# A change to a kernel

A Trainium2 kernel in Tile for eight cores. Each change is traced through the code before it is run; then its result is given, and at the end why.

## The inputs

From the reference program:

~~~python
kernel_name = 'mk_sandwich_d1_jaxref_r8_31ab17'
~~~

The reference program's inputs, by name, type and shape, before any split over the cores:

~~~text
L0_attn_x: bfloat16 [8, 256, 256]
L0_attn_w_qkv: bfloat16 [3072, 256]
L0_attn_w_o: bfloat16 [256, 2048]
L0_attn_qn_g: bfloat16 [128]
L0_attn_qn_b: bfloat16 [128]
L0_attn_kn_g: bfloat16 [128]
L0_attn_kn_b: bfloat16 [128]
L0_ffn_gate_w: bfloat16 [8, 256]
L0_ffn_w_gate: bfloat16 [8, 256, 176]
L0_ffn_w_up: bfloat16 [8, 256, 176]
L0_ffn_w_down: bfloat16 [8, 176, 256]
L0_ffn_shgate_w: bfloat16 [256]
L0_ffn_shw_gate: bfloat16 [256, 352]
L0_ffn_shw_up: bfloat16 [256, 352]
L0_ffn_shw_down: bfloat16 [352, 256]
~~~

## The kernel

This version passes the check below. Lines that stand in the diff are not repeated here, as marked.

~~~python
import numpy as np
import ml_dtypes
import concourse.bass as bass
import concourse.tile as tile
from concourse import mybir
from concourse.libnrt import PhysicalAddress, get_dma_mask_from_physical, logical_to_physical_core_id
BF = mybir.dt.bfloat16
HF = mybir.dt.float16
F32 = mybir.dt.float32
I32 = mybir.dt.int32
ACT = mybir.ActivationFunctionType
OP = mybir.AluOpType
AX = mybir.AxisListType
E, HE, HS = 8, 176, 352
NEH = 14
EPS = 1e-5
MAGIC = float(0x5F3759DF - (1 << 22))
def input_shard_spec():
    return {"L0_attn_x": (("core_a", "core_b", "hbm"), None, None)}
def _constants():
    eye = np.eye(128, dtype=np.float32)
    cen = eye - 1.0 / 128
    R = np.zeros((128, 128), np.float32)
    for d in range(64):
        R[d, d + 64] = -1.0
        R[d + 64, d] = 1.0
    inv = 1.0 / (1000000.0 ** (np.arange(0, 128, 2, dtype=np.float32) / 128))
    fr = np.outer(np.arange(256, dtype=np.float32), inv)
    cos = np.concatenate([np.cos(fr), np.cos(fr)], 1).T
    sin = np.concatenate([np.sin(fr), np.sin(fr)], 1).T
    i = np.arange(128)
# ... lines 32 to 38 stand in the diff
            sel[n // HE, n] = 1.0
        elif n < E * HE + HS:
            sel[8, n] = 1.0
    return pack.astype(np.float16), packb.astype(ml_dtypes.bfloat16), sel.astype(ml_dtypes.bfloat16)
def _send_to_rank0(tc, cc, slots, src, sem):
    total = 0
    for arm in tc.SwitchCoreId([mybir.EngineType.Pool], n=_arms()):
        rank = arm.logical % 8
        lg0 = arm.logical - rank
        p0 = logical_to_physical_core_id(lg0, arm.node_id_4, trn_type="TRN2")
        mask = get_dma_mask_from_physical(arm.pa.phys, p0)
        pa = PhysicalAddress.from_phys(p0)
        cc.remote_dma(
            slots[:, rank], src, remote_sem=sem, pid=pa.pnc, routing_id=pa.rid, dma_engine_mask=mask
        )
        total += bin(mask).count("1")
    return total
def kernel(tc, ins, outs):
    nc = tc.nc
    x_d = ins["L0_attn_x"]
    wqkv_d = ins["L0_attn_w_qkv"]
    wo_d = ins["L0_attn_w_o"]
    out_d = outs[0]
    pack_np, packb_np, sel_np = _constants()
    pack_d = nc.inline_tensor(pack_np, name="cpack")
    packb_d = nc.inline_tensor(packb_np, name="cpackb")
    sel_d = nc.inline_tensor(sel_np, name="csel")
    with (
        tc.sbuf_pool(name="const", bufs=1) as cp,
        tc.sbuf_pool(name="work", bufs=2) as wp,
        tc.psum_pool(name="psum", bufs=1) as pp,
    ):
        nc.scalar.preload_act_table_set("natural_log_exp_and_others")
        x_sb = cp.tile([128, 2, 256], BF, name="x_sb")
        for n in range(2):
            nc.sync.dma_start(out=x_sb[:, n], in_=x_d[0, n * 128:(n + 1) * 128, :])
        packa = cp.tile([128, 256], HF, name="packa")
        nc.scalar.dma_start(out=packa[:], in_=pack_d[:, 0:256])
# ... lines 77 to 84 stand in the diff
        vrow = cp.tile([4, 128], BF, name="vrow")
        for i, n in enumerate(("qn_g", "qn_b", "kn_g", "kn_b")):
            nc.gpsimd.dma_start(out=vrow[i:i + 1, :], in_=ins["L0_attn_" + n][:].unsqueeze(0))
        nc.scalar.dma_start(out=packb[:], in_=packb_d[:, :])
        nc.scalar.dma_start(out=packc[:], in_=pack_d[:, 256:1152])
        nc.sync.dma_start(out=w_nat[:, 0:4], in_=wv[:, 0:4])
        w_vT = cp.tile([128, 2, 512], BF, name="w_vT")
        nc.sync.dma_start(out=w_vT[:], in_=wqkv_d[2560:3072, :], transpose=True)
        nc.sync.dma_start(out=w_nat[:, 4:8], in_=wv[:, 4:8])
        nc.sync.dma_start(out=w_nat[:, 8:16], in_=wv[:, 8:16])
        w_oT = cp.tile([128, 16, 256], BF, name="w_oT")
        nc.sync.dma_start(out=w_oT[:], in_=wo_d[:, :], transpose=True)
        gw = cp.tile([128, 256], BF, name="gw")
        nc.gpsimd.memset(gw[:], 0.0)
        nc.sync.dma_start(out=gw[0:8, :], in_=ins["L0_ffn_gate_w"][:, :])
        nc.sync.dma_start(out=gw[8:9, :], in_=ins["L0_ffn_shgate_w"][:].unsqueeze(0))
        sel = cp.tile([128, NEH * 128], BF, name="sel")
        nc.sync.dma_start(out=sel[:], in_=sel_d[:, :])
        wg = cp.tile([128, 2, NEH * 128], BF, name="wg")
        wu = cp.tile([128, 2, NEH * 128], BF, name="wu")
        wd = cp.tile([128, NEH, 256], BF, name="wd")
        for w, a, b in ((wg, "w_gate", "shw_gate"), (wu, "w_up", "shw_up")):
            nc.gpsimd.memset(w[:, :, 1760:1792], 0.0)
            for c in range(2):
                nc.sync.dma_start(
                    out=w[:, c, 0:1408].rearrange("p (e h) -> p e h", e=8),
                    in_=ins["L0_ffn_" + a][:, c * 128:(c + 1) * 128, :].rearrange("e p h -> p e h"),
                )
            nc.sync.dma_start(
                out=w[:, :, 1408:1760], in_=ins["L0_ffn_" + b][:, :].rearrange("(c p) h -> p c h", p=128)
            )
        nc.gpsimd.memset(wd[:, 13, :], 0.0)
        nc.sync.dma_start(
            out=wd[:, 0:11, :],
            in_=ins["L0_ffn_w_down"][:, :, :].rearrange("e h d -> (e h) d").rearrange("(n p) d -> p n d", p=128),
        )
        shd = ins["L0_ffn_shw_down"]
        nc.sync.dma_start(out=wd[:, 11:13, :], in_=shd[0:256, :].rearrange("(n p) d -> p n d", p=128))
        nc.sync.dma_start(out=wd[0:96, 13, :], in_=shd[256:352, :])
        cbs = []
        for n in range(2):
            cb = cp.tile([128, 128], BF, name=f"cb{n}")
            nc.gpsimd.memset(cb[:], 0.0)
            cbs.append(cb)
        def mm(shape=(128, 512), dt=F32, tag="mm", bufs=2):
            return pp.tile(list(shape), dt, tag=tag, bufs=bufs, name=tag)
        def lnconst(val, name):
            t = cp.tile([128, 1], F32, name=name)
            nc.vector.memset(t[:], val)
# ... lines 134 to 178 stand in the diff
                    nc.tensor.matmul(
# ... lines 180 to 190 stand in the diff
                for hc in range(2):
                    nc.tensor.matmul(
                        ps[:, j], wT[:, hc, (h0 + j) * 128:(h0 + j + 1) * 128], xT[:, hc, n * 128:(n + 1) * 128],
# ... lines 194 to 250 stand in the diff
                    nc.tensor.matmul(
# ... lines 252 to 446 stand in the diff
        ) as cc:
            tot = []
            for n in range(2):
                cc.remote_dma_broadcast_einops(
                    every[n][:], o_sb[n][:], remote_sem=cc.sems[n], repeat="R p f -> S p R f"
                )
            for n in range(2):
                cc.wait_inc(cc.sems[n], 16, acquire=[every[n][:]])
        for n in range(2):
            nc.sync.dma_start(
                out=out_d[:, n * 128:(n + 1) * 128, :].rearrange("r p h -> p r h"), in_=every[n][:]
            )
~~~

## The check

Each version is built for the chip and then run in the instruction-level simulator with its race detector on. The run must end, and the outputs must be finite and agree with the reference within bounds. A version can fail by a data race, a semaphore race, a deadlock, NaN or inf, wrong values, a read of memory that it has not written, or a refusal by the build. The simulator fills memory that was never written with NaN and refuses most reads of bytes that still belong to an earlier tile. Tile gives a tile its slot at its first write; tiles of one tag take their slots in the order in which the code first writes them, while other ready work may be reordered; a deadlock over slots is found when the kernel is built. The race detector takes semaphore waits and drains, with what follows from them, as order. Queue order serves between TensorE's matmuls and transposes, except in the row-tile case below; on another engine it does not order a compute instruction's write after an earlier compute instruction's read, whatever the distance. It also counts as data races, when nothing orders them, two engines on one PSUM bank and 32-partition quadrant, reads included; two matmuls from different row tiles of one tiling mode into one bank and quadrant; and two Pool instructions in which different Q7 cores both read or both write the same 16 partitions, the cores being counted from each operand's start partition. A wait on an engine's compute instruction covers its earlier compute instructions. Most reads of SBUF or PSUM bytes last written under another tensor's name are refused, padding included.

## Change 1, to the kernel above

~~~diff
--- before.py
+++ after.py
@@ -32,7 +32,7 @@
     mask = np.where(i[None, :] > i[:, None], -1e30, 0.0).astype(np.float32)
     ones = np.full((128, 128), 1.0 / 128, np.float32)
     pack = np.concatenate([eye, cen, R.T, R, ones, cos, sin], 1)
-    packb = np.concatenate([eye, mask], 1)
+    packb = np.concatenate([eye, np.zeros_like(mask), mask], 1)
     sel = np.zeros((128, NEH * 128), np.float32)
     for n in range(NEH * 128):
         if n < E * HE:
@@ -77,8 +77,8 @@
         ident, cen = packa[:, 0:128], packa[:, 128:256]
         packc = cp.tile([128, 896], HF, name="packc")
         RT, R, ones = (packc[:, i * 128:(i + 1) * 128] for i in range(3))
-        packb = cp.tile([128, 256], BF, name="packb")
-        identb, mask = packb[:, 0:128], packb[:, 128:256]
+        packb = cp.tile([128, 384], BF, name="packb")
+        identb, mask = packb[:, 0:128], packb[:, 128:384]
         w_nat = cp.tile([128, 20, 256], BF, name="w_nat")
         wv = wqkv_d[:, :].rearrange("(b p) h -> p b h", p=128)
         nc.sync.dma_start(out=w_nat[:, 16:20], in_=wv[:, 16:20])
@@ -134,45 +134,63 @@
             return t
         eps_t = lnconst(EPS, "eps_t")
         lnD_t = lnconst(-0.5 * float(np.log(128.0)), "lnD_t")
-        def ln_stats(src, tag):
+        def ln_stats(src, tag, res):
             st = wp.tile([128, 6], F32, name=tag + "st")
             mv = wp.tile([128, 2], F32, name=tag + "mv")
+            h = wp.tile([128, 1], F32, name=tag + "h")
+            y = wp.tile([128, 1], F32, name=tag + "y")
+            a = wp.tile([128, 1], F32, name=tag + "a")
+            res += [mv[:, 0:1], y[:]]
             nc.vector.bn_stats(out=st[:], in_=src)
+            yield
             nc.vector.bn_aggr(out=mv[:], in_=st[:])
-            h = wp.tile([128, 1], F32, name=tag + "h")
+            yield
             nc.vector.tensor_scalar(
                 out=h[:], in0=mv[:, 1:2], scalar1=EPS, scalar2=0.5, op0=OP.add, op1=OP.mult
             )
-            y = wp.tile([128, 1], F32, name=tag + "y")
+            yield
             nc.vector.tensor_scalar(
                 out=y[:].bitcast(I32), in0=h[:].bitcast(I32), scalar1=-0.5, scalar2=MAGIC, op0=OP.mult, op1=OP.add
             )
-            a = wp.tile([128, 1], F32, name=tag + "a")
+            yield
             for _ in range(2):
                 nc.vector.scalar_tensor_tensor(
                     out=a[:], in0=y[:], scalar=h[:], in1=y[:], op0=OP.mult, op1=OP.mult
                 )
+                yield
                 nc.vector.scalar_tensor_tensor(
                     out=y[:], in0=a[:], scalar=1.5, in1=y[:], op0=OP.subtract, op1=OP.mult
                 )
-            return mv[:, 0:1], y[:]
-        def normalise(out, src, mean, rstd):
+                yield
+        def normalise(out, src, res):
             nc.vector.tensor_scalar(
-                out=out, in0=src, scalar1=mean, scalar2=rstd, op0=OP.subtract, op1=OP.mult
-            )
-        def transposed(yT, y, n):
+                out=out, in0=src, scalar1=res[0], scalar2=res[1], op0=OP.subtract, op1=OP.mult
+            )
+        def run(*gens):
+            gens = list(gens)
+            while gens:
+                for g in list(gens):
+                    if next(g, "end") == "end":
+                        gens.remove(g)
+        background = []
+        def tick(k=1):
+            for _ in range(k):
+                while background and next(background[0], "end") == "end":
+                    background.pop(0)
+        xT = cp.tile([128, 2, 256], HF, name="xT")
+        xn = [cp.tile([128, 256], HF, name=f"xn{n}") for n in range(2)]
+        def x_norm(n):
+            res = []
+            yield from ln_stats(x_sb[:, n], f"x{n}", res)
+            normalise(xn[n][:], x_sb[:, n], res)
+            yield
+        def transposed(yT, y, n, copy):
             ps = mm((128, 2, 128), HF, "T", 1)
             for c in range(2):
                 nc.tensor.transpose(ps[:, c], y[:, c * 128:(c + 1) * 128], ident)
-            nc.vector.tensor_copy(yT[:, :, n * 128:(n + 1) * 128], ps[:])
-        xT = cp.tile([128, 2, 256], HF, name="xT")
-        for n in range(2):
-            mean, rstd = ln_stats(x_sb[:, n], f"x{n}")
-            y = wp.tile([128, 256], HF, name="xn")
-            normalise(y[:], x_sb[:, n], mean, rstd)
-            transposed(xT, y, n)
+            copy(yT[:, :, n * 128:(n + 1) * 128], ps[:])
         wT = cp.tile([128, 2, 20 * 128], HF, name="wT")
-        def prep_w(b0):
+        def prep_w(b0, copies):
             for hc in range(2):
                 ps = mm()
                 for j in range(4):
@@ -180,11 +198,7 @@
                         ps[:, j * 128:(j + 1) * 128], w_nat[:, b0 + j, hc * 128:(hc + 1) * 128], cen,
                         start=True, stop=True,
                     )
-                dst = wT[:, hc, b0 * 128:(b0 + 4) * 128]
-                if hc == 0:
-                    nc.scalar.copy(dst, ps[:])
-                else:
-                    nc.vector.tensor_copy(dst, ps[:])
+                copies[hc](wT[:, hc, b0 * 128:(b0 + 4) * 128], ps[:])
         def project4(h0, n):
             ps = mm((128, 4, 128))
             for j in range(4):
@@ -194,57 +208,74 @@
                         start=hc == 0, stop=hc == 1,
                     )
             return ps
-        prep_w(16)
-        psv = mm((128, 4), BF, "sm", 1)
-        nc.tensor.transpose(psv[:], vrow[:], identb[0:4, 0:4])
-        vecf = cp.tile([128, 4], F32, name="vecf")
-        nc.vector.tensor_copy(vecf[:], psv[:])
-        AB = {}
+        AB = {nm: cp.tile([128, 2, 256], HF, name="AB" + nm) for nm in "qk"}
         cT = cp.tile([128, 2, 256], HF, name="cT")
-        psc = mm((128, 2, 256), F32, "S", 3)
-        cs = packc[:, 384:896].rearrange("p (a t) -> p a t", a=2)
-        for i, nm in enumerate("qk"):
-            t = cp.tile([128, 2, 256], HF, name="AB" + nm)
-            bb = wp.tile([128, 2, 256], HF, name="bb")
-            nc.vector.tensor_scalar_mul(t[:], cs, vecf[:, 2 * i:2 * i + 1])
-            nc.vector.tensor_scalar_mul(bb[:], cs, vecf[:, 2 * i + 1:2 * i + 2])
-            AB[nm] = t
-            nc.tensor.matmul(psc[:, i], ident, bb[:, 0], start=True, stop=False)
-            nc.tensor.matmul(psc[:, i], RT, bb[:, 1], start=False, stop=True)
-        nc.scalar.copy(cT[:], psc[:])
+        def tables():
+            psv = mm((128, 4), BF, "sm", 1)
+            nc.tensor.transpose(psv[:], vrow[:], identb[0:4, 0:4])
+            vecf = cp.tile([128, 4], F32, name="vecf")
+            nc.scalar.copy(vecf[:], psv[:])
+            psc = mm((128, 2, 256), F32, "S", 3)
+            cs = packc[:, 384:896].rearrange("p (a t) -> p a t", a=2)
+            bbs = []
+            def table(out, col):
+                nc.gpsimd.tensor_scalar(
+                    out=out, in0=cs, scalar1=vecf[:, col:col + 1], scalar2=1.0, op0=OP.mult, op1=OP.mult
+                )
+            table(AB["k"][:], 2)
+            for i, nm in ((1, "k"), (0, "q")):
+                bb = cp.tile([128, 2, 256], HF, name="bb" + nm)
+                table(bb[:], 2 * i + 1)
+                bbs.append((i, bb))
+            table(AB["q"][:], 0)
+            for i, bb in bbs:
+                nc.tensor.matmul(psc[:, i], ident, bb[:, 0], start=True, stop=False)
+                nc.tensor.matmul(psc[:, i], RT, bb[:, 1], start=False, stop=True)
+            nc.scalar.copy(cT[:], psc[:])
         kO = cp.tile([128, 2, 4, 256], HF, name="kO")
         def keys(n):
             ts = slice(n * 128, (n + 1) * 128)
             ps = project4(16, n)
             sq = wp.tile([128, 4, 128], BF, name="ksq")
-            nc.scalar.activation(out=sq[:], in_=ps[:], func=ACT.Square)
-            pv = mm((128, 4, 128), F32, "S", 3)
-            nc.tensor.matmul(pv[:], ones, sq[:], start=True, stop=True)
             rb = wp.tile([128, 4, 128], F32, name="krb")
-            nc.scalar.activation(out=rb[:], in_=pv[:], func=ACT.Ln, bias=eps_t[:])
             rbb = wp.tile([128, 4, 128], HF, name="krbb")
-            nc.scalar.activation(out=rbb[:], in_=rb[:], func=ACT.Exp, scale=-0.5)
             kn = wp.tile([128, 4, 128], HF, name="kn")
-            nc.vector.tensor_tensor(out=kn[:], in0=ps[:], in1=rbb[:], op=OP.mult)
             kt = wp.tile([128, 2, 4, 128], HF, name="kt")
-            for a in range(2):
+            hv = [slice(0, 2), slice(2, 4)]
+            for s in hv:
+                nc.scalar.activation(out=sq[:, s], in_=ps[:, s], func=ACT.Square)
+            yield
+            pvs = []
+            for s in hv:
+                pv = mm((128, 2, 128), F32, "S", 3)
+                nc.tensor.matmul(pv[:], ones, sq[:, s], start=True, stop=True)
+                pvs.append(pv)
+            for s, pv in zip(hv, pvs):
+                nc.scalar.activation(out=rb[:, s], in_=pv[:], func=ACT.Ln, bias=eps_t[:])
+                nc.scalar.activation(out=rbb[:, s], in_=rb[:, s], func=ACT.Exp, scale=-0.5)
+            yield
+            for s in hv:
+                nc.vector.tensor_tensor(out=kn[:, s], in0=ps[:, s], in1=rbb[:, s], op=OP.mult)
                 nc.vector.tensor_tensor(
-                    out=kt[:, a], in0=kn[:], in1=AB["k"][:, a, ts].unsqueeze(1).to_broadcast([128, 4, 128]),
-                    op=OP.mult,
-                )
-            ck = cT[:, 1, ts].unsqueeze(1).to_broadcast([128, 4, 128])
-            for v in range(2):
-                ps2 = mm((128, 4, 128), F32, "S", 3)
-                m1, m2 = ((ident, RT), (R, ident))[v]
-                nc.tensor.matmul(ps2[:], m1, ck, start=True, stop=False)
-                nc.tensor.matmul(ps2[:], m1, kt[:, 0], start=False, stop=False)
-                nc.tensor.matmul(ps2[:], m2, kt[:, 1], start=False, stop=True)
-                if v == 0:
-                    nc.vector.tensor_copy(kO[:, v, :, ts], ps2[:])
-                else:
-                    nc.scalar.copy(kO[:, v, :, ts], ps2[:])
-        CK = [cp.tile([128, 4, 128 * (n + 1)], BF, name=f"CK{n}") for n in range(2)]
-        def shift_scores(n):
+                    out=kt[:, :, s], in0=kn[:, s].unsqueeze(1).to_broadcast([128, 2, 2, 128]),
+                    in1=AB["k"][:, :, ts].unsqueeze(2).to_broadcast([128, 2, 2, 128]), op=OP.mult,
+                )
+            yield
+            ck = cT[:, 1, ts].unsqueeze(1).to_broadcast([128, 2, 128])
+            for s in hv:
+                for v in range(2):
+                    ps2 = mm((128, 2, 128), F32, "S", 3)
+                    m1, m2 = ((ident, RT), (R, ident))[v]
+                    nc.tensor.matmul(ps2[:], m1, ck, start=True, stop=False)
+                    nc.tensor.matmul(ps2[:], m1, kt[:, 0, s], start=False, stop=False)
+                    nc.tensor.matmul(ps2[:], m2, kt[:, 1, s], start=False, stop=True)
+                    if v == 0:
+                        nc.vector.tensor_copy(kO[:, v, s, ts], ps2[:])
+                    else:
+                        nc.scalar.copy(kO[:, v, s, ts], ps2[:])
+            yield
+        CK = [cp.tile([128, 4, 128 * (n + 1)], HF, name=f"CK{n}") for n in range(2)]
+        def shift_scores(n, copies):
             for jt in range(n + 1):
                 ps = mm((128, 4, 128), F32, "S", 3)
                 for g in range(4):
@@ -252,195 +283,274 @@
                         ps[:, g], cT[:, 0, n * 128:(n + 1) * 128], kO[:, 0, g, jt * 128:(jt + 1) * 128],
                         start=True, stop=True,
                     )
-                dst = CK[n][:, :, jt * 128:(jt + 1) * 128]
-                if jt == n:
-                    nc.vector.tensor_tensor(
-                        out=dst, in0=ps[:], in1=mask.unsqueeze(1).to_broadcast([128, 4, 128]), op=OP.add
-                    )
-                else:
-                    nc.scalar.copy(dst, ps[:])
+                copies[jt](CK[n][:, :, jt * 128:(jt + 1) * 128], ps[:])
         V = cp.tile([128, 2, 512], HF, name="V")
-        def values(n):
+        def values(n, copy):
             ps = mm((128, 512), F32, "S", 3)
             for hc in range(2):
                 nc.tensor.matmul(
                     ps[:], xT[:, hc, n * 128:(n + 1) * 128], w_vT[:, hc], start=hc == 0, stop=hc == 1
                 )
-            nc.scalar.copy(V[:, n], ps[:])
+            copy(V[:, n], ps[:])
         attnT = cp.tile([128, 16, 256], HF, name="attnT")
-        last = {}
-        def attend(n, g):
-            ts = slice(n * 128, (n + 1) * 128)
-            K = 128 * (n + 1)
-            ps = project4(4 * g, n)
-            sq = wp.tile([128, 4, 128], BF, name="qsq")
-            nc.scalar.activation(out=sq[:], in_=ps[:], func=ACT.Square)
-            t12 = wp.tile([128, 2, 4, 128], HF, name="t12")
-            for a in range(2):
-                nc.vector.tensor_tensor(
-                    out=t12[:, a], in0=ps[:], in1=AB["q"][:, a, ts].unsqueeze(1).to_broadcast([128, 4, 128]),
-                    op=OP.mult,
-                )
-            pvar = mm((128, 4), F32, "sm", 1)
-            for j in range(4):
-                nc.tensor.matmul(pvar[:, j:j + 1], sq[:, j], ones[:, 0:1], start=True, stop=True)
-            lnv = wp.tile([128, 4], F32, name="lnv")
-            nc.scalar.activation(out=lnv[:], in_=pvar[:], func=ACT.Ln, bias=eps_t[:])
-            rs = wp.tile([128, 4], F32, name="qrs")
-            nc.scalar.activation(out=rs[:], in_=lnv[:], func=ACT.Exp, scale=-0.5, bias=lnD_t[:])
-            sd = wp.tile([128, 4], F32, name="qsd")
-            nc.vector.scalar_tensor_tensor(
-                out=sd[:], in0=pvar[:], scalar=EPS, in1=rs[:], op0=OP.add, op1=OP.mult
-            )
-            dg = wp.tile([128, 4, 128], BF, name="dg")
-            for j in range(4):
-                nc.gpsimd.tensor_scalar(
-                    out=dg[:, j], in0=ident, scalar1=sd[:, j:j + 1], scalar2=float(np.sqrt(128.0)),
-                    op0=OP.mult, op1=OP.mult,
-                )
-            mx = wp.tile([128, 4], F32, name="mx")
-            nb = wp.tile([128, 4], F32, name="nb")
-            rsum = wp.tile([128, 4], F32, name="rsum")
-            rinv = wp.tile([128, 4], F32, name="rinv")
-            P = wp.tile([128, 4, 256], HF, name="P")
-            Pn = wp.tile([128, 4, 256], HF, name="Pn")
-            per = 4 if n == 0 else 2
-            for q0 in range(0, 4, per):
-                psS = mm((128, per, K), F32, "S", 3)
-                for j in range(per):
-                    h = q0 + j
-                    for a in range(2):
-                        nc.tensor.matmul(psS[:, j], t12[:, a, h], kO[:, a, g, 0:K], start=a == 0, stop=False)
-                    nc.tensor.matmul(psS[:, j], dg[:, h], CK[n][:, g], start=False, stop=True)
-                hs = slice(q0, q0 + per)
-                nc.vector.reduce_max(out=mx[:, hs], in_=psS[:], axis=AX.X)
+        class Unit:
+            def __init__(self, n, g):
+                self.n, self.g = n, g
+                self.ts = slice(n * 128, (n + 1) * 128)
+                self.K = 128 * (n + 1)
+            def queries(self):
+                ps = project4(4 * self.g, self.n)
+                self.sq = wp.tile([128, 4, 128], BF, name="qsq", bufs=3)
+                nc.scalar.activation(out=self.sq[:], in_=ps[:], func=ACT.Square)
+                self.t12 = wp.tile([128, 2, 4, 128], HF, name="t12", bufs=3)
+                for a in range(2):
+                    nc.vector.tensor_tensor(
+                        out=self.t12[:, a], in0=ps[:],
+                        in1=AB["q"][:, a, self.ts].unsqueeze(1).to_broadcast([128, 4, 128]), op=OP.mult,
+                    )
+                    tick()
+            def spread(self):
+                pvar = mm((128, 4), F32, "sm", 1)
+                for j in range(4):
+                    nc.tensor.matmul(pvar[:, j:j + 1], self.sq[:, j], ones[:, 0:1], start=True, stop=True)
+                lnv = wp.tile([128, 4], F32, name="lnv")
+                nc.scalar.activation(out=lnv[:], in_=pvar[:], func=ACT.Ln, bias=eps_t[:])
+                self.rs = wp.tile([128, 4], F32, name="qrs", bufs=3)
+                nc.scalar.activation(out=self.rs[:], in_=lnv[:], func=ACT.Exp, scale=-0.5, bias=lnD_t[:])
+                sd = wp.tile([128, 4], F32, name="qsd")
                 nc.vector.scalar_tensor_tensor(
-                    out=nb[:, hs], in0=mx[:, hs], scalar=-1.0, in1=rs[:, hs], op0=OP.mult, op1=OP.mult
-                )
-                for j in range(per):
-                    h = q0 + j
-                    last["exp"] = nc.scalar.activation(
-                        out=P[:, h, 0:K], in_=psS[:, j], func=ACT.Exp, scale=rs[:, h:h + 1],
-                        bias=nb[:, h:h + 1], accum_out=rsum[:, h:h + 1],
-                    )
-                nc.vector.reciprocal(out=rinv[:, hs], in_=rsum[:, hs])
-            psT = mm((128, n + 1, 4, 128), HF, "T", 1)
-            for h in range(4):
-                nc.gpsimd.tensor_scalar(
-                    out=Pn[:, h, 0:K], in0=P[:, h, 0:K], scalar1=rinv[:, h:h + 1], scalar2=1.0,
-                    op0=OP.mult, op1=OP.mult,
-                )
+                    out=sd[:], in0=pvar[:], scalar=EPS, in1=self.rs[:], op0=OP.add, op1=OP.mult
+                )
+                self.dg = wp.tile([128, 4, 128], HF, name="dg", bufs=3)
+                for j in range(4):
+                    nc.gpsimd.tensor_scalar(
+                        out=self.dg[:, j], in0=ident, scalar1=sd[:, j:j + 1], scalar2=float(np.sqrt(128.0)),
+                        op0=OP.mult, op1=OP.mult,
+                    )
+            def scores(self):
+                n, g, K = self.n, self.g, self.K
+                per = 4 if n == 0 else 2
+                self.psS = []
+                for q0 in range(0, 4, per):
+                    psS = mm((128, per, K), F32, "S", 3)
+                    mbc = mask[:, 256 - K:256].unsqueeze(1).to_broadcast([128, per, K])
+                    nc.tensor.matmul(psS[:], identb, mbc, start=True, stop=False)
+                    for j in range(per):
+                        h = q0 + j
+                        for a in range(2):
+                            nc.tensor.matmul(
+                                psS[:, j], self.t12[:, a, h], kO[:, a, g, 0:K], start=False, stop=False
+                            )
+                        nc.tensor.matmul(
+                            psS[:, j], self.dg[:, h], CK[n][:, g], start=False, stop=j == per - 1
+                        )
+                    self.psS.append((q0, per, psS))
+            def softmax(self):
+                n, K = self.n, self.K
+                mx = wp.tile([128, 4], F32, name="mx")
+                nb = wp.tile([128, 4], F32, name="nb")
+                rsum = wp.tile([128, 4], F32, name="rsum")
+                rinv = wp.tile([128, 4], F32, name="rinv")
+                P = wp.tile([128, 4, 256], HF, name="P")
+                self.Pn = wp.tile([128, 4, 256], HF, name="Pn")
+                for q0, per, psS in self.psS:
+                    hs = slice(q0, q0 + per)
+                    nc.vector.reduce_max(out=mx[:, hs], in_=psS[:], axis=AX.X)
+                    tick()
+                    nc.vector.scalar_tensor_tensor(
+                        out=nb[:, hs], in0=mx[:, hs], scalar=-1.0, in1=self.rs[:, hs], op0=OP.mult, op1=OP.mult
+                    )
+                    tick()
+                for q0, per, psS in self.psS:
+                    hs = slice(q0, q0 + per)
+                    for j in range(per):
+                        h = q0 + j
+                        nc.scalar.activation(
+                            out=P[:, h, 0:K], in_=psS[:, j], func=ACT.Exp, scale=self.rs[:, h:h + 1],
+                            bias=nb[:, h:h + 1], accum_out=rsum[:, h:h + 1],
+                        )
+                for q0 in (0, 2):
+                    hs = slice(q0, q0 + 2)
+                    nc.vector.reciprocal(out=rinv[:, hs], in_=rsum[:, hs])
+                    tick()
+                    for h in (q0, q0 + 1):
+                        nc.gpsimd.tensor_scalar(
+                            out=self.Pn[:, h, 0:K], in0=P[:, h, 0:K], scalar1=rinv[:, h:h + 1], scalar2=1.0,
+                            op0=OP.mult, op1=OP.mult,
+                        )
+            def values(self):
+                n, g = self.n, self.g
+                psT = mm((128, n + 1, 4, 128), HF, "T", 1)
+                for h in range(4):
+                    for jt in range(n + 1):
+                        nc.tensor.transpose(psT[:, jt, h], self.Pn[:, h, jt * 128:(jt + 1) * 128], ident)
+                PT = wp.tile([128, 2, 4, 128], HF, name="PT")
+                nc.vector.tensor_copy(PT[:, 0:n + 1], psT[:])
+                tick()
+                psO = mm((128, 4, 128), F32, "O", 1)
                 for jt in range(n + 1):
-                    nc.tensor.transpose(psT[:, jt, h], Pn[:, h, jt * 128:(jt + 1) * 128], ident)
-            PT = wp.tile([128, 2, 4, 128], HF, name="PT")
-            nc.vector.tensor_copy(PT[:, 0:n + 1], psT[:])
-            psO = mm((128, 4, 128), F32, "O", 1)
-            for jt in range(n + 1):
-                nc.tensor.matmul(psO[:], V[:, jt, g * 128:(g + 1) * 128], PT[:, jt], start=jt == 0, stop=jt == n)
-            nc.scalar.copy(attnT[:, 4 * g:4 * g + 4, ts], psO[:])
+                    nc.tensor.matmul(
+                        psO[:], V[:, jt, g * 128:(g + 1) * 128], PT[:, jt], start=jt == 0, stop=jt == n
+                    )
+                nc.scalar.copy(attnT[:, 4 * g:4 * g + 4, self.ts], psO[:])
         x1 = cp.tile([128, 2, 256], F32, name="x1")
         yT = cp.tile([128, 2, 256], HF, name="yT")
         gwT = cp.tile([128, 2, 16], BF, name="gwT")
-        psL = {}
+        routing = {}
         def gate_weights():
             psg = mm((128, 2, 128), BF, "T", 1)
             for c in range(2):
                 nc.tensor.transpose(psg[:, c], gw[:, c * 128:(c + 1) * 128], identb)
             nc.vector.tensor_copy(gwT[:], psg[:, :, 0:16])
-        def project_out(n):
+        def project_out(n, copy):
             ts = slice(n * 128, (n + 1) * 128)
             psA = mm((128, 256), F32, "O", 1)
             for h in range(16):
                 nc.tensor.matmul(psA[:], attnT[:, h, ts], w_oT[:, h], start=h == 0, stop=h == 15)
-            mean, rstd = ln_stats(psA[:], "a")
+            A = wp.tile([128, 256], F32, name="A")
+            nc.scalar.copy(A[:], psA[:])
+            yield
+            res = []
+            yield from ln_stats(A[:], "a", res)
             yy = wp.tile([128, 256], F32, name="yy")
-            normalise(yy[:], psA[:], mean, rstd)
+            normalise(yy[:], A[:], res)
+            yield
             nc.vector.tensor_tensor(out=x1[:, n], in0=yy[:], in1=x_sb[:, n], op=OP.add)
-            mean, rstd = ln_stats(x1[:, n], "y")
+            yield
+            res = []
+            yield from ln_stats(x1[:, n], "y", res)
             y = wp.tile([128, 256], HF, name="yn")
-            normalise(y[:], x1[:, n], mean, rstd)
-            transposed(yT, y, n)
+            normalise(y[:], x1[:, n], res)
+            yield
+            transposed(yT, y, n, copy)
+            yield
             psl = mm((128, 16), F32, "sm", 1)
             for c in range(2):
                 nc.tensor.matmul(psl[:], yT[:, c, ts], gwT[:, c, :], start=c == 0, stop=c == 1)
             lg = cp.tile([128, 16], F32, name=f"lg{n}")
             nc.vector.tensor_copy(lg[:], psl[:])
-            psL[n] = lg
+            yield
+            m8 = cp.tile([128, 8], F32, name=f"m8{n}")
+            nc.vector.max(out=m8[:], in_=lg[:, 0:8])
+            yield
+            hm = cp.tile([128, 1], F32, name=f"hm{n}")
+            nc.vector.tensor_scalar(
+                out=hm[:], in0=m8[:, 0:1], scalar1=m8[:, 1:2], scalar2=-0.5, op0=OP.add, op1=OP.mult
+            )
+            yield
+            routing[n] = lg, m8, hm
         combT = cp.tile([128, 256], BF, name="combT")
         def route(n):
-            lg = psL[n]
-            m8 = wp.tile([128, 8], F32, name="m8")
-            nc.vector.max(out=m8[:], in_=lg[:, 0:8])
-            hm = wp.tile([128, 1], F32, name="hm")
-            nc.vector.tensor_scalar(
-                out=hm[:], in0=m8[:, 0:1], scalar1=m8[:, 1:2], scalar2=-0.5, op0=OP.add, op1=OP.mult
-            )
+            lg, m8, hm = routing[n]
             th = wp.tile([128, 9], F32, name="th")
             nc.scalar.activation(out=th[:, 0:8], in_=lg[:, 0:8], func=ACT.Tanh, bias=hm[:])
             nc.scalar.activation(out=th[:, 8:9], in_=lg[:, 8:9], func=ACT.Tanh, scale=0.5)
             wv_ = wp.tile([128, 9], F32, name="wsel")
             nc.vector.tensor_scalar(out=wv_[:], in0=th[:], scalar1=0.5, scalar2=0.5, op0=OP.mult, op1=OP.add)
+            yield
             cb = cbs[n]
             nc.vector.scalar_tensor_tensor(
                 out=cb[:, 0:8], in0=lg[:, 0:8], scalar=m8[:, 1:2], in1=wv_[:, 0:8], op0=OP.is_ge, op1=OP.mult
             )
             nc.vector.tensor_copy(cb[:, 8:9], wv_[:, 8:9])
+            yield
             psc_ = mm((128, 128), BF, "T", 1)
             nc.tensor.transpose(psc_[:], cb[:], identb)
             nc.vector.tensor_copy(combT[:, n * 128:(n + 1) * 128], psc_[:])
+            yield
         hT = cp.tile([128, NEH, 256], BF, name="hT")
         def experts(n):
             ts = slice(n * 128, (n + 1) * 128)
-            for m0 in range(0, NEH, 4):
-                k = min(4, NEH - m0)
+            blocks = [(m0, min(4, NEH - m0)) for m0 in range(0, NEH, 4)]
+            sus = []
+            for m0, k in blocks:
                 psG = mm((128, k, 128))
                 psU = mm((128, k, 128))
+                for w, ps in ((wg, psG), (wu, psU)):
+                    for j in range(k):
+                        cs_ = slice((m0 + j) * 128, (m0 + j + 1) * 128)
+                        for c in range(2):
+                            nc.tensor.matmul(ps[:, j], w[:, c, cs_], yT[:, c, ts], start=c == 0, stop=c == 1)
+                sg = wp.tile([128, 4, 128], BF, name="sg")
+                nc.scalar.activation(out=sg[:, 0:k], in_=psG[:], func=ACT.Silu)
+                su = wp.tile([128, 4, 128], BF, name="su", bufs=8)
+                nc.vector.tensor_tensor(out=su[:, 0:k], in0=psU[:], in1=sg[:, 0:k], op=OP.mult)
+                sus.append(su)
+                yield
+            for (m0, k), su in zip(blocks, sus):
                 psC = mm((128, k, 128), F32, "S", 3)
                 for j in range(k):
                     cs_ = slice((m0 + j) * 128, (m0 + j + 1) * 128)
-                    for w, ps in ((wg, psG), (wu, psU)):
-                        for c in range(2):
-                            nc.tensor.matmul(ps[:, j], w[:, c, cs_], yT[:, c, ts], start=c == 0, stop=c == 1)
                     nc.tensor.matmul(psC[:, j], sel[:, cs_], combT[:, ts], start=True, stop=True)
-                sg = wp.tile([128, 4, 128], BF, name="sg")
-                nc.scalar.activation(out=sg[:, 0:k], in_=psG[:], func=ACT.Silu)
-                su = wp.tile([128, 4, 128], BF, name="su")
-                nc.vector.tensor_tensor(out=su[:, 0:k], in0=psU[:], in1=sg[:, 0:k], op=OP.mult)
                 nc.vector.tensor_tensor(out=hT[:, m0:m0 + k, ts], in0=psC[:], in1=su[:, 0:k], op=OP.mult)
+                yield
         o_sb = [cp.tile([128, 256], BF, name=f"o_sb{n}") for n in range(2)]
         def finish(n):
             ts = slice(n * 128, (n + 1) * 128)
             psD = mm((128, 256), F32, "O", 1)
             for m in range(NEH):
                 nc.tensor.matmul(psD[:], hT[:, m, ts], wd[:, m], start=m == 0, stop=m == NEH - 1)
-            mean, rstd = ln_stats(psD[:], "d")
+            res = []
+            yield from ln_stats(psD[:], "d", res)
             yy = wp.tile([128, 256], F32, name="yy")
-            normalise(yy[:], psD[:], mean, rstd)
+            normalise(yy[:], psD[:], res)
+            yield
             nc.vector.tensor_tensor(out=o_sb[n][:], in0=yy[:], in1=x1[:, n], op=OP.add)
-        keys(0)
-        values(0)
-        shift_scores(0)
-        for g in range(4):
-            prep_w(4 * g)
-            attend(0, g)
-            if g == 0:
-                keys(1)
-                values(1)
-                shift_scores(1)
-        gate_weights()
-        for g in range(4):
-            attend(1, g)
-            if g == 0:
-                project_out(0)
-        with tc.issue_after(last["exp"].ins):
-            route(0)
-            experts(0)
-        project_out(1)
-        with tc.issue_after(last["exp"].ins):
-            route(1)
-            finish(0)
-            experts(1)
-            finish(1)
+            yield
+        sc, ve = nc.scalar.copy, nc.vector.tensor_copy
+        ordered = {mybir.EngineType.PE, mybir.EngineType.Activation, mybir.EngineType.DVE, mybir.EngineType.Pool}
+        with tc.manual_schedule(engines=ordered):
+            prep_w(16, (sc, sc))
+            run(x_norm(0), x_norm(1))
+            for n in range(2):
+                transposed(xT, xn[n], n, ve)
+            tables()
+            units = [Unit(n, g) for n in range(2) for g in range(4)]
+            k0 = keys(0)
+            next(k0)
+            prep_w(0, (ve, ve))
+            next(k0)
+            values(0, ve)
+            units[0].queries()
+            next(k0)
+            units[0].spread()
+            prep_w(4, (sc, ve))
+            next(k0)
+            shift_scores(0, (ve,))
+            k1 = keys(1)
+            units[1].queries()
+            for i, u in enumerate(units):
+                u.scores()
+                if i + 2 < 4:
+                    prep_w(4 * (i + 2), (sc, ve))
+                if i + 1 < 8:
+                    units[i + 1].spread()
+                u.softmax()
+                if i + 2 < 8:
+                    units[i + 2].queries()
+                if i == 4:
+                    background.append(project_out(0, ve))
+                if i > 0:
+                    units[i - 1].values()
+                if i == 1:
+                    next(k1), next(k1)
+                if i == 2:
+                    next(k1), next(k1)
+                    shift_scores(1, (sc, sc))
+                    values(1, sc)
+                if i == 3:
+                    gate_weights()
+            while background:
+                tick()
+            e0 = experts(0)
+            next(e0)
+            units[7].values()
+            next(e0)
+            po = project_out(1, sc)
+            next(po)
+            run(po, route(0), e0)
+            run(route(1), finish(0), experts(1))
+            run(finish(1))
         every = [cp.tile([128, 8, 256], BF, name=f"every{n}") for n in range(2)]
         with tc.collective(
             replica_groups=[list(range(8))], shared_outs=[e[:] for e in every], sems=2
~~~

### Trace

1. The hunks, in order.
 - `packb` gains a zero block: three 128-column blocks.
 - The SBUF tile `packb` becomes [128, 384]; `mask` becomes columns 128:384.
 - `ln_stats` becomes a generator filling `res`; `run`, `background`, `tick`, `x_norm` are new; `transposed` and `prep_w` take copy functions (tags T, mm).
 - `tables` replaces the inline table code (sm, S; Pool `tensor_scalar` into `AB`, `bb`).
 - `keys` becomes a four-part generator working on head halves (mm held, S); `CK` becomes fp16 without mask; `values` takes a copy.
 - `attend` becomes `Unit` (`queries`, `spread`, `scores`, `softmax`, `values`; tags mm, sm, S, T, O), with `tick()` calls between parts.
 - `project_out`, `route`, `experts`, `finish` become generators.
 - The driver becomes one explicit order under `tc.manual_schedule` on four engines.

2. Mask constants. The array is [eye | 0 | causal], 384 wide, and `nc.scalar.dma_start(out=packb[:], in_=packb_d[:, :])` matches the tile. `mask[:, 256 - K:256]` with K=128 gives packb columns 256:384, causal; with K=256 it gives zeros then causal. That is the right mask for each `n`, so this place holds.

3. Score accumulation. Can one opening matmul serve several heads? `matmul(psS[:], identb, mbc, start=True, stop=False)` writes 4×128 or 2×256 = 512 fp32, exactly one 2 KiB bank, and sets every column. The heads follow with `start=False`. By the Trainium skill's PSUM page, a matmul without `first_mm` adds where the bit is set, and no second opener clears it. Masked scores are about -1e30, times `rs` still finite, and the exponential gives 0. Sound.

4. `keys` shapes. `kt[:, :, s]` is [128,2,2,128]; `kn[:, s].unsqueeze(1)` is [128,1,2,128]; `AB["k"][:, :, ts].unsqueeze(2)` is [128,2,1,128]. Both broadcast to the output with three free dims. `pv` and `ps2` take 256 fp32 each. Pool's `table` reads `packc` and `vecf`, both SBUF, so no Pool operand is in PSUM.

5. Slots, early part. PSUM tags need mm 2 + S 3 + T 1 + sm 1 + O 1 = 8 banks. Could `k0` holding an mm slot stop PE? After the first `next(k0)`, one mm slot is held until `kn` is written. `prep_w(0, (ve, ve))` puts hc=0 in the other slot; hc=1 waits for the DVE copy of hc=0, which waits on nothing later. Slots come from the free pool, so the held one is not demanded. `units[0].queries()` takes the same second slot after the copy of hc=1. In S, `psc` goes with `nc.scalar.copy(cT[:], psc[:])`, then two `pv` tiles and the `values` tile fill three slots, each with an evacuation already in order. The four `ps2` tiles cycle over three slots with copies interleaved. No cycle.

6. Slots, loop. At i=1, `next(k1), next(k1)` holds one mm slot into i=2, where `units[4].queries()` uses the other; `next(k1)` then reads `ps` and frees it. For n=1, `scores` holds two S slots, and the exponentials of the same unit stand before the next `scores`. `spread(i+1)` reads a `sq` whose Square was issued in the prior trip. No cycle appears here either.

7. Order of weights and keys. `prep_w(8)` in i=0 precedes `units[2].queries()`; `prep_w(12)` in i=1 precedes `units[3].queries()`. At i=2, `k1` ends and `shift_scores(1, ...)` and `values(1, sc)` run, before `units[4].scores()` at i=4. The writers precede the readers.

8. Background work. When does `project_out(0, ve)` first run, and are all 16 heads of `attnT[:, h, 0:128]` written by then? Unit index 0..3 is (n=0, g=0..3). `attnT[:, 4 * g:4 * g + 4, self.ts]` is written at the end of `Unit.values`. The calls go: i=1 `units[0].values()`, i=2 `units[1]`, i=3 `units[2]`, i=4 `units[3]`. So after i=3 heads 0..11 are written for tokens 0:128; heads 12..15 are not.

9. Trip i=4 by hand: `u.scores()`, `units[5].spread()`, `u.softmax()` (background still empty, its ticks do nothing), `units[6].queries()`, then `background.append(project_out(0, ve))`, then `units[3].values()`. Inside it: four transposes into `psT`, `nc.vector.tensor_copy(PT[:, 0:n + 1], psT[:])`, then `tick()`. That tick finds one generator and calls `next` on it for the first time.

10. What that first `next` traces. `project_out(0)` runs up to its first yield: `psA = mm((128, 256), F32, "O", 1)`, then for h in 0..15 `matmul(psA[:], attnT[:, h, ts], w_oT[:, h], ...)`, and `nc.scalar.copy(A[:], psA[:])`. Only after it returns does `units[3].values()` trace `psO` and `nc.scalar.copy(attnT[:, 12:16, 0:128], psO[:])`.

11. Could a dependency rescue it? Dependencies follow the traced accesses: for h=12..15 the read at 0:128 has no earlier writer, so the later copy becomes a write after the read. Manual order on PE likewise puts the 16 matmuls before `psO`'s. Nothing else writes `attnT`: no memset, and it is a `bufs=1` const tile. Heads 12..15 × 128 fp16 columns, 1 KiB per partition, are therefore read unwritten. The O tag does not block: `psA` is freed by the `A` copy, then `psO` takes the bank.

12. Remaining places. `routing[0]` is filled before `route(0)`, because `while background: tick()` drains it. `su` with bufs=8 covers the four tiles of each `experts` call. `units[7].values()` finishes before `project_out(1, sc)` is started, so the n=1 projection does not repeat the problem.

13. Weighing. One fault was found and it is certain on every schedule: the first tick after the append falls inside `units[3].values()`, ahead of the write of heads 12..15. The forecast is that the check fails on a read of never-written `attnT` bytes.

Verdict before the run: it reads memory that it has not written, or goes out of bounds (chance of passing: 4 in 100).

### Result

The version read memory that it had not written, or went out of bounds.

~~~text
concourse.bass_interp.WorkerFailure: Worker process crashed during simulation: 1 (exit code 1), 2 (exit code 1), 3 (exit code 1), 4 (exit code 1), 5 (exit code 1), 6 (exit code 1), 7 (exit code 1), 8 (exit code 1)
Worker 1 raised RuntimeError: Attempt to read data for sbuf tensor attnT_167 (id: 34) accessed memory that's uninitialized
(The other workers' errors are in this exception's `raised`, and on stderr.)
~~~

## Trying a fix

Steps 8 to 11 found this fault: `attnT_167` in the message is `attnT`, whose heads 12..15 at tokens 0:128 are unwritten at the tick inside `units[3].values()`. A repair must queue `project_out(0, ve)` only after that call.

~~~diff
--- before.py
+++ after.py
@@ -529,8 +529,8 @@
                 if i + 2 < 8:
                     units[i + 2].queries()
+                if i > 0:
+                    units[i - 1].values()
                 if i == 4:
                     background.append(project_out(0, ve))
-                if i > 0:
-                    units[i - 1].values()
                 if i == 1:
                     next(k1), next(k1)
~~~

The first tick that finds the generator now stands in the softmax of trip 5, after all 16 heads are written for tokens 0:128. `psA` follows the last `psO` copy, and no tick falls while a T or sm tile is held. The drain loop still fills `routing[0]`, and `route` writes `combT` in the round where `e0` first reads it. The remaining risk is a fault in the late phase that the crash hid, or a numeric bound; both look small. Chance of passing: 88 in 100.

The patched version passed the check.

The run confirms the new order: all 16 heads are written before the projection reads them, and no second fault shows. It does not confirm a chip, where the patched version was not run. The patch cures the fault. It gives up one early start: the projection's first part no longer stands inside `units[3].values()` but after the first `reduce_max` of trip 5. The try was too strict in saying that a repair must queue the generator after that call: moving the `tick()` in `Unit.values` below `nc.scalar.copy(attnT[:, 4 * g:4 * g + 4, self.ts], psO[:])` would also put the write before the read (not run).

## Why change 1 failed

The deciding rule, from how dependencies are traced, is that they follow the order of the accesses in the code: a read traced before its only writer waits for nothing, and the late write becomes a write after the read. Before the change, `project_out(0)` was a plain call after all four `attend(0, g)` calls had returned, so no part of it could start inside one of them.

A chip would be harmed too: the instruction order is fixed in the program, so the projection would use whatever bytes SBUF held for four heads and give wrong output (not run).

The trace in hindsight. The forecast was right, by the right cause. Steps 9 to 11 decided it, and they hold. Recounted: 4 heads × 128 columns × 2 bytes is 1 KiB per partition, and i=1 to 3 write heads 0 to 11. Step 1 is loose where it puts the `tick()` calls between the parts of `Unit`: they stand inside `queries`, `softmax` and `values`, as step 9 reads the one in `values`.

The message bears out step 11's answer that no dependency rescues the read. The slot arguments of steps 5 and 6 are supported by the patched version, which keeps those lines and passes. Step 12 names the drain as what fills `routing[0]`, and that still holds with the later start: 23 ticks fall in trips 5 to 7, and `while background` makes the last two of the 25 calls of `next`. No step rested on left-out lines; the trace named no second fault.

To carry over. When work is turned into a generator advanced by ticks placed inside other functions, find the first tick after it is queued and check that every buffer its first part reads has been traced as written by then, including by the function that holds the tick. Each later part needs the same check at the earliest tick that can reach it.
